# A change to a kernel

A Trainium2 kernel in Tile for eight cores. Each change is traced through the code before it is run; then its result is given, and at the end why.

## The inputs

From the reference program:

~~~python
kernel_name = 'mk_decoder_postln_d1_seqx_r4_000eb5'
~~~

The reference program's inputs, by name, type and shape, before any split over the cores:

~~~text
x: bfloat16 [1, 2048, 256]
ctx_1024: bfloat16 [1, 1601, 256]
L0_attn_Wq: bfloat16 [256, 512]
L0_attn_Wk: bfloat16 [256, 512]
L0_attn_Wv: bfloat16 [256, 512]
L0_attn_Wo: bfloat16 [512, 256]
L0_attn_bo: bfloat16 [256]
L0_xattn_Wq: bfloat16 [256, 256]
L0_xattn_bq: bfloat16 [256]
L0_xattn_Wk: bfloat16 [256, 256]
L0_xattn_bk: bfloat16 [256]
L0_xattn_Wv: bfloat16 [256, 256]
L0_xattn_bv: bfloat16 [256]
L0_xattn_Wo: bfloat16 [256, 256]
L0_xattn_bo: bfloat16 [256]
L0_ffn_gate_w: bfloat16 [16, 256]
L0_ffn_w1: bfloat16 [16, 128, 256]
L0_ffn_w3: bfloat16 [16, 128, 256]
L0_ffn_w2: bfloat16 [16, 256, 128]
L0_ffn_sw1: bfloat16 [128, 256]
L0_ffn_sw3: bfloat16 [128, 256]
L0_ffn_sw2: bfloat16 [256, 128]
~~~

## The kernel

This version passes the check below. Parts that the changes do not touch are left out, as marked.

~~~python
from concourse import bass, mybir
from concourse.masks import make_identity
BF = mybir.dt.bfloat16
F16 = mybir.dt.float16
F32 = mybir.dt.float32
I32 = mybir.dt.int32
ALU = mybir.AluOpType
ACT = mybir.ActivationFunctionType
AX = mybir.AxisListType
ENG = mybir.EngineType
GROUPS = [list(range(8))]
P = 128
NH = 16
HD = 16
NK = 1601
NCH = 13
EPS = 1e-5
SAFE_LO = 1e-25
SAFE_HI = 1e25
def input_shard_spec():
    c = ("core_a", "core_b", "hbm")
    return {
        "x": (None, c, None),
        "L0_ffn_w1": (c, None, None),
        "L0_ffn_w3": (c, None, None),
        "L0_ffn_w2": (c, None, None),
        "L0_attn_Wo": (("core_a", "core_b"), "hbm"),
    }
def kernel(tc, ins, outs):
# ... lines 30 to 40 left out
    ):
        def big(name):
            return ps_s.tile([P, 1024], F32, name=name, tag="s")
        def misc(name, shape=(P, 512), dt=F32):
            return ps_m.tile(list(shape), dt, name=name, tag="m")
        def sb(name, shape, dt):
            return cst.tile(list(shape), dt, name=name)
# ... lines 48 to 61 left out
        bias = sb("bias", [P, 3, 2], BF)
# ... lines 63 to 67 left out
        def wload(eng, dst, key):
            eng.dma_start(out=dst[:], in_=ins[key].rearrange("(a p) f -> p a f", p=P))
# ... lines 70 to 101 left out
        KVW = 2 * 192 + 2 * NH * 17
# ... lines 103 to 116 left out
        warm = sb("warm", [P, 512], BF)
# ... lines 118 to 125 left out
        def layernorm_tail(st, rs):
            mv = wk.tile([P, 2], F32, name="mv", tag="mv")
            y = wk.tile([P, 1], F32, name="y", tag="y")
            hv = wk.tile([P, 1], F32, name="hv", tag="hv")
            nc.vector.bn_aggr(mv[rs, :], st[rs, :])
            nc.vector.tensor_scalar(hv[rs, :], mv[rs, 1:2], EPS, None, ALU.add)
            nc.gpsimd.tensor_tensor(y[rs, :], hv[rs, :], mhalf[rs, 0:1], ALU.pow)
            return mv, y
        def layernorm_parts(src, rs):
            st = wk.tile([P, 6], F32, name="st", tag="st")
            nc.vector.bn_stats(st[rs, :], src)
            return layernorm_tail(st, rs)
# ... lines 138 to 140 left out
        for _ in range(6):
            nc.tensor.matmul(pw[:, 0:512], warm[:, 0:P], warm[:], start=True, stop=True)
        xT = sb("xT", [P, 2, 256], BF)
        pt = misc("pxT", (P, 2, 256), BF)
# ... lines 145 to 163 left out
        KTL = sb("KTL", [P, 2, 65], F16)
# ... lines 165 to 169 left out
        pcs = [ps_o.tile([P, 260], F32, name="pcA", tag="o"), ps_y.tile([P, 260], F32, name="pcB", tag="y")]
# ... lines 171 to 185 left out
        with tc.collective(replica_groups=GROUPS, shared_outs=[ca[:]], sems=1) as cc:
            (recv,) = cc.sems
            cc.remote_dma_broadcast_einops(ca[:], cx[:].rearrange("p j d f -> p (j d) f"), remote_sem=recv, rearrange="R p S f -> S p R f")
            cc.wait_inc(recv, 16, acquire=[ca[:]])
        pk2 = misc("pk2", (P, 2, 256))
        for hf in range(2):
# ... lines 192 to 200 left out
        KVg = cst.tile([P, 8, KVW], F16, name="KVg", tag="KVg")
        KTg = KVg[:, :, 0:384].rearrange("p r (h f) -> p r h f", h=2)
        vg = KVg[:, :, 384:KVW].rearrange("p r (u h e) -> p r u h e", u=2, h=NH)
        eq = cst.tile([P, 2, 512], F32, name="eq", tag="eq")
        qn = sb("qn", [P, 2, 512], F16)
        qT = sb("qT", [P, 4, 256], F16)
        NDEN = 49
        den = sb("den", [P, NDEN], F32)
# ... lines 209 to 216 left out
        def eqv(t):
            return eq[:, t, :].rearrange("p (h d) -> p h d", h=8)
        def qsum(t):
            nc.vector.tensor_reduce(sq[:, t, :], eqv(t), AX.X, ALU.add)
            nc.vector.reciprocal(rq[:, t, :], sq[:, t, :])
        def qmul(t):
            nc.vector.tensor_tensor(qn[:, t, :].rearrange("p (h d) -> p h d", h=8), eqv(t),
                                    rq[:, t, :].unsqueeze(2).to_broadcast([P, 8, 64]), ALU.mult)
        def qtrans(t):
            pt = misc("pqT", (P, 4, P), F16)
            for j in range(4):
                nc.tensor.transpose(pt[:, j, :], qn[:, t, j * P:(j + 1) * P], ident16[:])
            nc.scalar.copy(qT[:, :, t * P:(t + 1) * P], pt[:])
# ... lines 230 to 246 left out
        rs = sb("rs", [P, 1], F32)
        g16 = sb("g16", [P, P], F16)
        qsum(0)
        nc.vector.tensor_reduce(cs[:], ca[:].rearrange("p r f -> p f r"), AX.X, ALU.add)
        nc.vector.reciprocal(rs[:], cs[:, 64:65])
        qmul(0)
        pG = misc("pG")
# ... lines 254 to 257 left out
        Gall = sb("Gall", [P, 8, P], F16)
        with tc.collective(replica_groups=GROUPS, shared_outs=[Gall[:]], sems=1) as cc:
            (recv,) = cc.sems
            cc.remote_dma_broadcast_einops(Gall[:], g16[:], remote_sem=recv, repeat="R p f -> S p R f")
            cc.wait_inc(recv, 16, acquire=[Gall[:]])
        with tc.collective(replica_groups=GROUPS, shared_outs=[KVg[:]], sems=1) as cc:
            (recv,) = cc.sems
            cc.remote_dma_broadcast_einops(KVg[:], kvm[:], remote_sem=recv, repeat="R p f -> S p R f")
            cc.wait_inc(recv, 16, acquire=[KVg[:]])
        nc.gpsimd.tensor_copy(den[:, 48:49], cs[:, 64:65])
        bvb = sb("bvb", [P, 2], BF)
        crow = sb("crow", [1, 256], BF)
# ... lines 270 to 273 left out
        KB = sb("KB", [P, 2, 4, P], F16)
        vB = sb("vB", [P, 4, NH, 17], F16)
        def warmup(tile, c, w=512):
            for _ in range(c):
                nc.tensor.matmul(tile[:, 0:w], warm[:, 0:P], warm[:, 0:w], start=True, stop=True)
        pwd = big("pwarm2")
        ptl = misc("ptl", (P, 2, P), BF)
# ... lines 281 to 288 left out
        for t in range(2):
            pa = (ps_o, ps_y)[t].tile([P, 256], F32, name="pa%d" % t, tag="oy"[t])
            nc.tensor.matmul(pa[:], ident[:], xs[:, t, :], start=True, stop=False)
            nc.tensor.matmul(pa[:], ones[0:1, :], bob[0:1, :], start=False, stop=False)
            pas.append(pa)
        qtrans(1)
        x1 = sb("x1", [P, 2, 256], F32)
        x16 = sb("x16", [P, 2, 256], F16)
        x1T = sb("x1T", [P, 2, 2, P], F16)
        QT = sb("QT", [P, 2, 2, P], F16)
        Qm = cst.tile([P, 4, 2, 8, 64], F16, name="Qm", tag="Qm")
        def attn1(t):
            for j in range(4):
                nc.tensor.matmul(pas[t][:], qT[:, j, t * P:(t + 1) * P],
                                 Gall[:, 2 * j:2 * j + 2, :].rearrange("p r f -> p (r f)"), start=False, stop=j == 3)
        def post1c(t):
            pt = misc("px1T", (P, 2, P), F16)
            for a in range(2):
                nc.tensor.transpose(pt[:, a, :], x16[:, t, a * P:(a + 1) * P], ident16[:])
            nc.vector.tensor_copy(x1T[:, t, :, :], pt[:])
        def qproj(t):
            pq = misc("pQT")
            for hf in range(2):
                for a in range(2):
                    nc.tensor.matmul(pq[:, hf * P:(hf + 1) * P], wxq[:, a, hf * P:(hf + 1) * P], x1T[:, t, a, :], start=a == 0, stop=a == 1)
            for hf in range(2):
                nc.vector.tensor_scalar(QT[:, t, hf, :], pq[:, hf * P:(hf + 1) * P], biasf[:, 0, hf:hf + 1], None, ALU.add)
        def qmask(i, eng):
            t, u = divmod(i, 2)
            for hf in range(2):
                eng.tensor_tensor(Qm[:, i, hf, :, :], mask[:], QT[:, t, hf, u * 64:(u + 1) * 64].unsqueeze(1).to_broadcast([P, 8, 64]), ALU.mult)
        def xapply(t, mv, y):
            nc.vector.tensor_scalar(x1[:, t, :], pas[t][:], mv[:, 0:1], y[:], ALU.subtract, ALU.mult)
            nc.gpsimd.tensor_tensor(x1[:, t, :], x1[:, t, :], crb[:], ALU.add)
        attn1(0)
        attn1(1)
# ... lines 325 to 332 left out
        for hf in range(2):
            nc.scalar.activation(KTL[:, hf, :], pl[:, hf * 65:hf * 65 + 65], ACT.Identity, bias=biasf[:, 1, hf:hf + 1])
        nc.scalar.copy(vL[0:65, :, 0:16], pl[0:65, 256:512].rearrange("p (h d) -> p h d", d=HD))
        pr = misc("pr")
        for a in range(2):
            nc.tensor.matmul(pr[0:1, 0:256], bvb[:, a:a + 1], wxo[:, a, :], start=a == 0, stop=a == 1)
        nc.vector.tensor_tensor(crow[:], pr[0:1, 0:256], bxo[:], ALU.add)
        warmup(pwd, 5)
        nc.vector.tensor_scalar(x16[:, 0, :], pas[0][:], mva[:, 0:1], ya[:], ALU.subtract, ALU.mult)
        post1c(0)
# ... lines 343 to 347 left out
        QT1 = sb("QT1", [P, P], F16)
        nc.vector.tensor_scalar(QT[:, 0, 0, :], pq0[:], biasf[:, 0, 0:1], None, ALU.add)
        nc.scalar.activation(QT1[:], pq1[:], ACT.Identity, bias=biasf[:, 0, 1:2])
        for hf, q in enumerate((QT[:, 0, 0, 0:64], QT1[:, 0:64])):
            nc.vector.tensor_tensor(Qm[:, 0, hf, :, :], mask[:], q.unsqueeze(1).to_broadcast([P, 8, 64]), ALU.mult)
        nc.gpsimd.tensor_copy(QT[:, 0, 1, :], QT1[:])
        prb = misc("prb")
# ... lines 355 to 361 left out
        for u in range(2):
            us = slice(u * 64, u * 64 + 64)
            nc.gpsimd.tensor_copy(vB[us], vg[us].rearrange("p (i w) u h e -> p i w u h e", w=2)[:, :, u, 1, :, :])
        with tc.collective(replica_groups=GROUPS, shared_outs=[wall[:]], sems=1) as cc:
            (recv,) = cc.sems
            cc.remote_dma_broadcast_einops(wall[:], wmine[:].rearrange("p e f -> p (e f)"), remote_sem=recv, repeat="R p f -> S p R f")
            cc.wait_inc(recv, 16, acquire=[wall[:]])
        def prep_gen():
            qmask(1, nc.gpsimd)
# ... lines 371 to 383 left out
            nc.vector.tensor_copy(identf[:], ident[:])
            pt = misc("pg", (P, 2, 16), BF)
            for a in range(2):
                nc.tensor.transpose(pt[:, a, :], gwn[:, a * P:(a + 1) * P], ident[0:16, 0:16])
# ... lines 388 to 390 left out
            yield
            with tc.collective(replica_groups=GROUPS, shared_outs=[xwall[:]], sems=1) as cc:
                (recv,) = cc.sems
                cc.remote_dma_broadcast_einops(xwall[:], xw[:], remote_sem=recv, repeat="R p f -> S p R f")
                cc.wait_inc(recv, 16, acquire=[xwall[:]])
        ob = sb("ob", [P, 2, 256], F16)
        S2 = den[:, 16:48].rearrange("p (i h) -> p i h", i=4)
        def extract(i, acc):
            t, u = divmod(i, 2)
            us = slice(u * 64, u * 64 + 64)
            rc = S2[:, i, :]
            nc.vector.reciprocal(rc[0:64, :], acc[0:64, :, 16])
            nc.vector.reciprocal(rc[64:128, :], acc[64:128, :, 33])
            obv = ob[:, t, :].rearrange("p (j h d) -> p j h d", h=2, d=HD)
            for h in range(2):
                hs = slice(h * 64, h * 64 + 64)
                nc.vector.tensor_tensor(obv[us, :, h, :], acc[hs, :, 17 * h:17 * h + 16],
                                        rc[hs, :].unsqueeze(2).to_broadcast([64, 8, HD]), ALU.mult)
        yfree = {"free": True}
        uses = []
        def wt(e):
            return wall[:, e // 2, (e % 2) * 768:(e % 2) * 768 + 768] if e < 16 else wsh[:, :]
        def moe_gen(t, p0, p1, name, sink, ne=2, state=None):
            rs = slice(p0, p1)
            n = p1 - p0
            state = {} if state is None else state
            yield
            pt = misc("poT", (P, 2, n), F16)
            for a in range(2):
                nc.tensor.transpose(pt[:, a, :], ob[rs, t, a * P:(a + 1) * P], ident16[rs, rs])
            obT = wk.tile([P, 2, n], F16, name="obT" + name, tag="obT")
            nc.vector.tensor_copy(obT[:], pt[:])
            yield
            yield
            pa = misc("pa2")
            for a in range(2):
                nc.tensor.matmul(pa[rs, 0:256], obT[:, a, :], wxo[:, a, :], start=a == 0, stop=a == 1)
            r2 = wk.tile([P, 256], F32, name="r2", tag="r" + name)
            nc.vector.tensor_tensor(r2[rs, :], pa[rs, 0:256], x1[rs, t, :], ALU.add)
            mv, y = layernorm_parts(r2[rs, :], rs)
            yield
            yield
            yield
            yield
            x2 = wk.tile([P, 256], F32, name="x2", tag="x2")
# ... lines 436 to 441 left out
            x2Tf = wk.tile([P, 2, n], F32, name="x2Tf" + name, tag="x2Tf")
            nc.vector.tensor_copy(x2Tf[:], pt[:])
            x2T = wk.tile([P, 2, n], F16, name="x2T" + name, tag="x2T")
            nc.gpsimd.tensor_copy(x2T[:], x2Tf[:])
            yield
            yield
            pg = misc("pgl")
            for a in range(2):
                nc.tensor.matmul(pg[rs, 0:16], x2Tf[:, a, :], gT[:, a, :], start=a == 0, stop=a == 1)
            lg = wk.tile([P, 16], F32, name="lg", tag="lg")
            nc.vector.tensor_copy(lg[rs, :], pg[rs, 0:16])
            m8 = wk.tile([P, 8], F32, name="m8", tag="m8")
            nc.vector.max(m8[rs, :], lg[rs, :])
            nm = wk.tile([P, 1], F32, name="nm", tag="nm")
            nc.vector.tensor_scalar(nm[rs, :], m8[rs, 0:1], -1.0, None, ALU.mult)
            nc.vector.memset(m8[rs, 4:8], 3.0e38)
            rep = wk.tile([P, 16], F32, name="rep", tag="rep")
            nc.vector.match_replace(rep[rs, :], m8[rs, :], lg[rs, :], -3.0e38)
            groups = [list(range(e, min(e + ne, 17))) for e in range(0, 17, ne)]
            G = len(groups)
            w = ne * n
            hs, ths = {}, {}
            sl = wk.tile([P, 17, n], BF, name="sl", tag="sl")
            Bs = wk.tile([P, 16, n], F16, name="Bs" + name, tag="Bs")
            cw = wk.tile([P, 16], F16, name="cw", tag="cw")
            def hmm(g):
                ph = misc("ph")
                for i, e in enumerate(groups[g]):
                    W = wt(e)
                    for k in range(2):
                        for a in range(2):
                            nc.tensor.matmul(ph[:, k * w + i * n:k * w + (i + 1) * n], W[:, k * 256 + a * P:k * 256 + (a + 1) * P],
                                             x2T[:, a, :], start=a == 0, stop=a == 1)
                hs[g] = ph
            def tanh(g):
                m = len(groups[g]) * n
                ths[g] = wk.tile([P, 256], BF, name="th", tag="th")
                nc.scalar.activation(ths[g][:, 0:m], hs[g][:, 0:m], ACT.Tanh, scale=0.5)
            def flat(tile, g):
                return tile[:, groups[g][0]:groups[g][-1] + 1, :].rearrange("p e q -> p (e q)")
            def act(g):
                m = len(groups[g]) * n
                nc.vector.scalar_tensor_tensor(flat(sl, g), ths[g][:, 0:m], 1.0, hs[g][:, 0:m], ALU.add, ALU.mult)
                nc.vector.tensor_tensor(flat(sl, g), flat(sl, g), hs[g][:, w:w + m], ALU.mult)
            def spread():
                pcw = ps_y.tile([16, n], F16, name="pcw", tag="y")
                nc.tensor.transpose(pcw[:], cw[rs, :], ident16[rs, rs])
                cwT = wk.tile([16, n], F16, name="cwT", tag="cwT")
                nc.vector.tensor_copy(cwT[:], pcw[:])
                uses.append(0)
                dr = nc.dram_tensor("cw_%s%d" % (name, len(uses)), [16, n], F16)
                nc.sync.dma_start(out=dr[:, :], in_=cwT[:])
                nc.sync.dma_start(out=Bs[:].rearrange("p e q -> p (e q)"),
                                  in_=dr[:, :].rearrange("e q -> (e q)").rearrange("(o f) -> o f", o=1).to_broadcast([P, 16 * n]))
            hmm(0)
            yield
            for g in range(G):
                if g == 1:
                    el = wk.tile([P, 16], F32, name="el", tag="el")
                    nc.scalar.activation(el[rs, :], lg[rs, :], ACT.Exp, bias=nm[rs, :])
                tanh(g)
                yield
                if g == 1:
                    s4 = wk.tile([P, 1], F32, name="s4", tag="s4")
                    sel = wk.tile([P, 16], F32, name="sel", tag="sel")
                    nc.vector.scalar_tensor_tensor(sel[rs, :], rep[rs, :], -2.9e38, el[rs, :], ALU.is_le, ALU.mult, accum_out=s4[rs, :])
                    nc.vector.reciprocal(s4[rs, :], s4[rs, :])
                    nc.vector.tensor_scalar(cw[rs, :], sel[rs, :], s4[rs, :], None, ALU.mult)
                act(g)
                if g + 1 < G:
                    hmm(g + 1)
                if g == 2:
                    while not yfree["free"]:
                        yield
                        yield
                    spread()
                yield
            for _ in range(3 if ne > 2 else 0):
                yield
                yield
            yfree["free"] = False
            py = ps_y.tile([P, 256], F32, name="py", tag="y")
            pyT = py[:, 0:2 * n].rearrange("p (a q) -> p a q", a=2)
            quads = [list(range(e, min(e + 4, 17))) for e in range(0, 17, 4)]
            for c in range(len(quads) + 1):
                yield
                if c > 0:
                    for e in quads[c - 1]:
                        for a in range(2):
# ... lines 531 to 533 left out
                    v = sl[:, 4 * c:4 * c + 4, :]
                    nc.vector.tensor_tensor(v, v, Bs[:, 4 * c:4 * c + 4, :], ALU.mult)
                yield
            yT = wk.tile([P, 2, n], BF, name="yT" + name, tag="yT")
            nc.scalar.copy(yT[:], pyT)
            yfree["free"] = True
            state["py_free"] = True
            yield
            yield
            pz = misc("pz", (P, 256), BF)
            for a in range(2):
                nc.tensor.transpose(pz[0:n, a * P:(a + 1) * P], yT[:, a, :], ident[:])
            state["pz"] = True
            yield
            r3 = wk.tile([P, 256], F32, name="r3", tag="r" + name)
            nc.vector.tensor_tensor(r3[rs, :], pz[0:n, 0:256], x2[rs, :], ALU.add)
            st = wk.tile([P, 6], F32, name="st3", tag="st")
            nc.vector.bn_stats(st[rs, :], r3[rs, :])
            yield
# ... lines 553 to 555 left out
            yo = wk.tile([P, 256], BF, name="yo", tag="yo")
# ... lines 557 to 559 left out
        def moe_tail(t, p0, p1, name, sink):
            rs = slice(p0, p1)
            n = p1 - p0
            pt = misc("poT", (P, 2, n), F16)
            for a in range(2):
                nc.tensor.transpose(pt[:, a, :], ob[rs, t, a * P:(a + 1) * P], ident16[rs, rs])
            obT = w1.tile([P, 2, n], F16, name="obT" + name, tag="obT")
            nc.vector.tensor_copy(obT[:], pt[:])
            pa = big("pa2")
            nc.tensor.matmul(pa[rs, 0:256], identf[rs, rs], x1[rs, t, :], start=True, stop=False)
            yield
            for a in range(2):
                nc.tensor.matmul(pa[rs, 0:256], obT[:, a, :], wxo[:, a, :], start=False, stop=a == 1)
            mv, y = layernorm_parts(pa[rs, 0:256], rs)
            yield
            warmup(ps_o.tile([P, 512], F32, name="pwarm3", tag="o"), 5)
            x2 = w1.tile([P, 256], F32, name="x2", tag="x2")
            nc.vector.tensor_scalar(x2[rs, :], pa[rs, 0:256], mv[rs, 0:1], y[rs, :], ALU.subtract, ALU.mult)
            pt = misc("px2T", (P, 2, n))
            for a in range(2):
                nc.tensor.transpose(pt[:, a, :], x2[rs, a * P:(a + 1) * P], identf[rs, rs])
            yield
            x2Tf = w1.tile([P, 2, n], F32, name="x2Tf" + name, tag="x2Tf")
            nc.vector.tensor_copy(x2Tf[:], pt[:])
            x2T = w1.tile([P, 2, n], F16, name="x2T" + name, tag="x2T")
            nc.scalar.copy(x2T[:], pt[:])
            pg = misc("pgl")
            for a in range(2):
                nc.tensor.matmul(pg[rs, 0:16], x2Tf[:, a, :], gT[:, a, :], start=a == 0, stop=a == 1)
            yield
            lg = pg[rs, 0:16]
            m8 = w1.tile([P, 8], F32, name="m8", tag="m8")
            nc.vector.max(m8[rs, :], lg)
            nm = w1.tile([P, 1], F32, name="nm", tag="nm")
            nc.vector.tensor_scalar(nm[rs, :], m8[rs, 0:1], -1.0, None, ALU.mult)
            nc.vector.memset(m8[rs, 4:8], 3.0e38)
            rep = w1.tile([P, 16], F32, name="rep", tag="rep")
            yield
            nc.vector.match_replace(rep[rs, :], m8[rs, :], lg, -3.0e38)
            el = w1.tile([P, 16], F32, name="el", tag="el")
            nc.scalar.activation(el[rs, :], lg, ACT.Exp, bias=nm[rs, :])
            groups = [list(range(8)), [16], list(range(8, 12)), list(range(12, 16))]
            phs = [big("phA"), ps_o.tile([P, 256], F32, name="phS", tag="o"), None, None]
            phs[2] = phs[3] = big("phB")
            off1 = [0, 0, 0, 512]
            off3 = [512, n, 256, 768]
            def hmm(g):
                for i, e in enumerate(groups[g]):
                    W = wt(e)
                    for k, o in enumerate((off1[g], off3[g])):
                        for a in range(2):
                            nc.tensor.matmul(phs[g][:, o + i * n:o + (i + 1) * n], W[:, k * 256 + a * P:k * 256 + (a + 1) * P],
                                             x2T[:, a, :], start=a == 0, stop=a == 1)
            def cols(g):
                return len(groups[g]) * n
            ths = {}
            def tanh(g):
                m = cols(g)
                ths[g] = w1.tile([P, m], BF, name="tht%d" % g, tag="tht%d" % g)
                nc.scalar.activation(ths[g][:], phs[g][:, off1[g]:off1[g] + m], ACT.Tanh, scale=0.5)
            hmm(0)
            hmm(1)
            cw = w1.tile([P, 17], F16, name="cw", tag="cwt")
            s4 = w1.tile([P, 1], F32, name="s4", tag="s4")
            rs4 = w1.tile([P, 1], F32, name="rs4", tag="rs4")
            nc.vector.scalar_tensor_tensor(cw[rs, 0:16], rep[rs, :], -2.9e38, el[rs, :], ALU.is_le, ALU.mult, accum_out=s4[rs, :])
            nc.vector.tensor_copy(cw[rs, 16:17], s4[rs, :])
            tanh(0)
            tanh(1)
            hmm(2)
            yield
            pbs = [misc("pbA"), misc("pbB")]
            Bs = w1.tile([P, 17, n], F16, name="Bs" + name, tag="Bst")
            for e in list(range(8)) + [16] + list(range(8, 16)):
                dst = pbs[e // 8][:, (e % 8) * n:(e % 8 + 1) * n] if e < 16 else phs[1][:, 128:128 + n]
                nc.tensor.matmul(dst, cw[rs, e:e + 1].to_broadcast([n, P]), ident16[rs, rs], start=True, stop=True)
            hmm(3)
            nc.scalar.copy(Bs[:, 0:8, :].rearrange("p e q -> p (e q)"), pbs[0][:])
            nc.scalar.copy(Bs[:, 16, :], phs[1][:, 128:128 + n])
            tanh(2)
            nc.scalar.copy(Bs[:, 8:16, :].rearrange("p e q -> p (e q)"), pbs[1][:])
            tanh(3)
            py = ps_y.tile([P, 256], F32, name="py", tag="y")
            sls = [w1.tile([P, cols(g)], BF, name="slt%d" % g, tag="slt%d" % g) for g in range(4)]
            acs = [w1.tile([P, cols(g)], BF, name="act%d" % g, tag="act%d" % g) for g in range(4)]
            def dve(stage, g):
                if stage == 0:
                    nc.vector.scalar_tensor_tensor(sls[g][:], ths[g][:], 1.0, phs[g][:, off1[g]:off1[g] + cols(g)], ALU.add, ALU.mult)
                elif stage == 1:
                    nc.vector.tensor_tensor(sls[g][:], sls[g][:], phs[g][:, off3[g]:off3[g] + cols(g)], ALU.mult)
                else:
                    e0 = groups[g][0]
                    nc.vector.tensor_tensor(acs[g][:], sls[g][:], Bs[:, e0:e0 + len(groups[g]), :].rearrange("p e q -> p (e q)"), ALU.mult)
                    for i, e in enumerate(groups[g]):
                        nc.tensor.matmul(py[rs, :], acs[g][:, i * n:(i + 1) * n], wt(e)[:, 512:768], start=e == 0, stop=e == 15)
            for stage, g in ((0, 0), (0, 1), (1, 0), (1, 1), (0, 2), (2, 0), (2, 1), (1, 2), (0, 3), (2, 2), (1, 3)):
                dve(stage, g)
            nc.vector.reciprocal(rs4[rs, :], s4[rs, :])
            dve(2, 3)
            yield
            r3 = w1.tile([P, 256], F32, name="r3", tag="r" + name)
            nc.vector.scalar_tensor_tensor(r3[rs, :], py[rs, :], rs4[rs, :], x2[rs, :], ALU.mult, ALU.add)
            mv, y = layernorm_parts(r3[rs, :], rs)
            yield
            yo = w1.tile([P, 256], BF, name="yo", tag="yo")
            nc.vector.tensor_scalar(yo[rs, :], r3[rs, :], mv[rs, 0:1], y[rs, :], ALU.subtract, ALU.mult)
            sink(t, rs, name, yo)
            yield
        oview = out[0].rearrange("(r p t) c -> p r t c", r=8, t=2)
        yalls = [sb("yall%d" % t, [P, 8, 256], BF) for t in range(2)]
        def gather_out(t, rs, name, yo):
            yall = yalls[t]
            with tc.collective(replica_groups=GROUPS, shared_outs=[yall[rs]], sems=1) as cc:
                (recv,) = cc.sems
                cc.remote_dma_broadcast_einops(yall[rs], yo[rs, :], remote_sem=recv, repeat="R p f -> S p R f")
                cc.wait_inc(recv, 16, acquire=[yall[rs]])
            nc.sync.dma_start(out=oview[rs, :, t, :], in_=yall[rs])
        ORDER = [12] + list(range(12))
        units = [(i, j) for i in range(4) for j in ORDER]
        def kl(j, hf):
            if j < 8:
                return KTg[:, j, hf, 0:P]
            if j < 12:
                return KB[:, hf, j - 8, :]
            return KTL[:, hf, :]
        def vr(j, q):
            v = vg[:, j, 0, 2 * q:2 * q + 2, :] if j < 8 else vB[:, j - 8, 2 * q:2 * q + 2, :] if j < 12 else vL[0:65, 2 * q:2 * q + 2, :]
            return v.rearrange("p h e -> p (h e)")
        pes = {}
        accs = {}
        def score(k):
            i, j = units[k]
            n = P if j < 12 else 65
            ps = big("sc")
            for hf in range(2):
                nc.tensor.matmul(ps[0:n, hf * 512:(hf + 1) * 512], kl(j, hf),
                                 Qm[:, i, hf, :, :].rearrange("p h q -> p (h q)"), start=True, stop=True)
            pe = pp.tile([P, NH, 64], BF, name="pe", tag="pe")
            nc.scalar.activation(pe[0:n].rearrange("p h q -> p (h q)"), ps[0:n, :], ACT.Exp, scale=0.25)
            pes[k] = pe
        def pvmm(k):
            i, j = units[k]
            n = P if j < 12 else 65
            if j == ORDER[0]:
                accs[i] = ps_o.tile([P, 8, 34], F32, name="acc", tag="o")
            for q in range(8):
                nc.tensor.matmul(accs[i][:, q, :], pes[k][0:n, 2 * q:2 * q + 2, :].rearrange("p h q -> p (h q)"),
                                 vr(j, q),
                                 start=(j == ORDER[0] and q == 0), stop=j == ORDER[-1], skip_group_check=True)
        prep = prep_gen()
        bg = []
        def step(gs):
            for g in list(gs):
                try:
                    next(g)
                except StopIteration:
                    if g in bg:
                        bg.remove(g)
        state = {"py_free": False}
        N = len(units)
        score(0)
        score(1)
        for k in range(N):
            step(bg)
            if k + 2 < N:
                score(k + 2)
            pvmm(k)
            i, j = units[k]
            if j == ORDER[-1]:
                extract(i, accs[i])
            if k == N - 1:
                tail = moe_tail(1, 64, 128, "t", gather_out)
                next(tail)
            step(bg)
            step([prep])
            if j == ORDER[-1]:
                if i < 3:
                    bg.append(moe_gen(i // 2, (i % 2) * 64, (i % 2) * 64 + 64, "ab"[i % 2], gather_out, ne=2 if i < 2 else 4, state=state if i == 2 else None))
        next(tail)
        okg = sb("okg", [P, NDEN], F32)
        cnt = sb("cnt", [P, 2], F32)
        cntall = sb("cntall", [P, 8, 2], F32)
        bad = sb("bad", [1, 1], I32)
        nc.vector.tensor_scalar(okg[:], den[:], SAFE_LO, None, ALU.is_ge)
        nc.vector.scalar_tensor_tensor(okg[:], den[:], SAFE_HI, okg[:], ALU.is_le, ALU.mult)
        nc.vector.tensor_reduce(cnt[:], okg[:].unsqueeze(1).to_broadcast([P, 2, NDEN]), AX.X, ALU.add)
        with tc.collective(replica_groups=GROUPS, shared_outs=[cntall[:]], sems=1) as cc:
            (recv,) = cc.sems
            cc.remote_dma_broadcast_einops(cntall[:], cnt[:], remote_sem=recv, repeat="R p f -> S p R f")
            cc.wait_inc(recv, 16, acquire=[cntall[:]])
        while not state["py_free"]:
            step(bg)
        for _ in tail:
            step(bg)
            step(bg)
        while bg:
            step(bg)
        pb = misc("pbad")
        nc.tensor.matmul(pb[0:1, 0:16], onesf[:, 0:1], cntall[:].rearrange("p r f -> p (r f)"), start=True, stop=True)
        tot = wk.tile([1, 1], F32, name="tot", tag="tot")
        nc.vector.tensor_reduce(tot[:], pb[0:1, 0:16], AX.X, ALU.add)
        nc.vector.tensor_scalar(bad[:], tot[:], float(2 * 8 * P * NDEN) - 0.5, None, ALU.is_lt)
        vbad = nc.values_load(bad[0:1, 0:1], min_val=0, max_val=1)
        man.__exit__(None, None, None)
        def exact():
            def fb(name, shape, dt=F32):
                return cst.tile(list(shape), dt, name="fb_" + name)
# ... lines 767 to 770 left out
            xTa = cst.tile([P, 2, 16, P], BF, name="fb_xTa", tag="Qm")
# ... lines 772 to 778 left out
            V32 = cst.tile([P, NCH, 256], F32, name="fb_V32", tag="KVg")
            for j in range(NCH):
                n = P if j < 12 else 65
                cf = wk.tile([P, 256], BF, name="fcf", tag="yo")
                if n < P:
# ... lines 784 to 788 left out
                cfT = wk.tile([P, 2, P], BF, name="fcfT", tag="th")
# ... lines 790 to 794 left out
                for hf in range(2):
                    nc.vector.tensor_scalar(K32[:, hf, j, :], pk[:, hf * P:(hf + 1) * P], biasf[:, 1, hf:hf + 1], None, ALU.add)
                pv = misc("fV")
                for a in range(2):
                    nc.tensor.matmul(pv[:, 0:256], cfT[:, a, :], wxv[:, a, :], start=a == 0, stop=a == 1)
                nc.vector.tensor_copy(V32[:, j, :], pv[:, 0:256])
            G32 = cst.tile([P, 4, 256], F32, name="fb_G32", tag="eq")
# ... lines 802 to 806 left out
            for j in range(4):
                js = slice(j * P, (j + 1) * P)
                for g in range(4):
# ... lines 810 to 812 left out
                    nc.vector.tensor_copy(kT[:, g * 512:(g + 1) * 512], pk[:])
                nc.vector.tensor_reduce(kst[:, 0:1], kT[:], AX.X, ALU.max)
                nc.vector.tensor_scalar(kst[:, 1:2], kst[:, 0:1], -1.0, None, ALU.mult)
                nc.scalar.activation(kT[:], kT[:], ACT.Exp, bias=kst[:, 1:2])
                nc.vector.tensor_reduce(kst[:, 2:3], kT[:], AX.X, ALU.add)
                nc.vector.reciprocal(kst[:, 3:4], kst[:, 2:3])
                pcx = ps_o.tile([P, P], F32, name="fpc", tag="o")
                for i in range(16):
# ... lines 821 to 824 left out
                    ev = wk.tile([P, 2 * P], F32, name="fev", tag="r")
# ... lines 826 to 828 left out
                nc.vector.tensor_copy(wo32[:].rearrange("p (w f) -> p w f", w=2), xwall[:, 2 * j:2 * j + 2, 512:640])
                pg = misc("fg")
                for h in range(2):
                    hs = slice(h * 64, h * 64 + 64)
                    nc.tensor.matmul(pg[hs, 0:256], c32[hs, hs], wo32[hs, :], start=True, stop=True)
                nc.vector.tensor_scalar(G32[:, j, :], pg[:, 0:256], kst[:, 3:4], 0.125, ALU.mult, ALU.mult)
            xbf = fb("xbf", [P, 256], BF)
            x32 = fb("x32", [P, 256])
# ... lines 837 to 847 left out
            ALLR = slice(0, P)
            with tc.For_i(0, 8, 1) as r:
                for t in range(2):
                    nc.vector.tensor_copy(xbf[:], xwall[:, bass.ds(r, 1), t * 256:(t + 1) * 256].rearrange("p o c -> p (o c)"))
                    nc.vector.tensor_tensor(x32[:], xbf[:], bob[:], ALU.add)
                    pt = misc("fxi", (P, 2, P), BF)
                    for a in range(2):
# ... lines 855 to 859 left out
                    pqv = pq[:].rearrange("p (h d) -> p h d", h=8)
                    nc.vector.tensor_reduce(qst[:, 0, :], pqv, AX.X, ALU.max)
                    nc.vector.tensor_tensor(q32[:], pqv, qst[:, 0, :].unsqueeze(2).to_broadcast([P, 8, 64]), ALU.subtract)
                    nc.scalar.activation(q32[:], q32[:], ACT.Exp)
                    nc.vector.tensor_reduce(qst[:, 1, :], q32[:], AX.X, ALU.add)
                    nc.vector.reciprocal(qst[:, 2, :], qst[:, 1, :])
                    nc.vector.tensor_tensor(q32[:], q32[:], qst[:, 2, :].unsqueeze(2).to_broadcast([P, 8, 64]), ALU.mult)
                    pt = misc("fqT", (P, 4, P))
                    for j in range(4):
                        nc.tensor.transpose(pt[:, j, :], q32[:, 2 * j:2 * j + 2, :].rearrange("p h d -> p (h d)"), identf[:])
                    nc.vector.tensor_copy(qT32[:], pt[:])
                    pa = misc("fa")
                    for j in range(4):
                        nc.tensor.matmul(pa[:, 0:256], qT32[:, j, :], G32[:, j, :], start=j == 0, stop=j == 3)
                    r1 = wk.tile([P, 256], F32, name="fr1", tag="r")
                    nc.vector.tensor_tensor(r1[:], pa[:, 0:256], x32[:], ALU.add)
                    mv, y = layernorm_parts(r1[:], ALLR)
                    nc.vector.tensor_scalar(x1f[:], r1[:], mv[:, 0:1], y[:], ALU.subtract, ALU.mult)
                    nc.vector.tensor_tensor(x1[:, t, :], x1f[:], crb[:], ALU.add)
                    pt = misc("fx1", (P, 2, P))
                    for a in range(2):
# ... lines 881 to 886 left out
                    for hf in range(2):
                        nc.vector.tensor_scalar(QT32[:, hf, :], pq[:, hf, :], biasf[:, 0, hf:hf + 1], None, ALU.add)
                    for h in range(NH):
                        hf = h // 8
                        nc.vector.tensor_scalar(Qh[:], QT32[:, hf, :], maskc[:, h % 8:h % 8 + 1], None, ALU.mult)
                        s0, s1 = big("fs0"), big("fs1")
                        for c in range(2):
                            nc.tensor.matmul(s0[:, c * 512:(c + 1) * 512], Qh[:], K32f[:, hf, c * 512:(c + 1) * 512], start=True, stop=True)
                        nc.tensor.matmul(s1[:, 0:512], Qh[:], K32f[:, hf, 1024:1536], start=True, stop=True)
                        nc.tensor.matmul(s1[:, 512:577], Qh[:], K32f[:, hf, 1536:1601], start=True, stop=True)
                        nc.vector.tensor_reduce(hst[:, 0:1], s0[:], AX.X, ALU.max)
                        nc.vector.tensor_reduce(hst[:, 1:2], s1[:, 0:577], AX.X, ALU.max)
                        nc.vector.tensor_tensor(hst[:, 2:3], hst[:, 0:1], hst[:, 1:2], ALU.max)
                        nc.vector.tensor_scalar(hst[:, 3:4], hst[:, 2:3], -0.25, None, ALU.mult)
                        nc.scalar.activation(pf[:, 0:1024], s0[:], ACT.Exp, bias=hst[:, 3:4], scale=0.25)
                        nc.scalar.activation(pf[:, 1024:1601], s1[:, 0:577], ACT.Exp, bias=hst[:, 3:4], scale=0.25)
                        nc.vector.tensor_reduce(hst[:, 4:5], pf[:, 0:1601], AX.X, ALU.add)
                        nc.vector.reciprocal(hst[:, 5:6], hst[:, 4:5])
                        po = ps_o.tile([P, HD], F32, name="fpo", tag="o")
                        for g in range(4):
                            w = 4 if g < 3 else 1
                            n = P if g < 3 else 65
                            pt = misc("fp", (P, 4, P))
                            for c in range(w):
                                j = 4 * g + c
                                nc.tensor.transpose(pt[0:n, c, :], pf[:, j * P:j * P + n], identf[:])
                            pT = wk.tile([P, 4, P], F32, name="fpT", tag="fpT")
                            nc.vector.tensor_copy(pT[0:n, 0:w, :], pt[0:n, 0:w, :])
                            for c in range(w):
                                j = 4 * g + c
                                nc.tensor.matmul(po[:], pT[0:n, c, :], V32[0:n, j, h * HD:(h + 1) * HD], start=j == 0, stop=j == NCH - 1)
                        nc.vector.tensor_scalar(ob[:, t, h * HD:(h + 1) * HD], po[:], hst[:, 5:6], None, ALU.mult)
                    def store(t, rs, name, yo):
                        nc.sync.dma_start(out=oview[rs, bass.ds(r, 1), t, :].rearrange("p o c -> p (o c)"), in_=yo[rs, :])
# ... lines 921 to 926 left out
~~~

## The check

Each version is built for the chip and then run in the instruction-level simulator with its race detector on. The run must end, and the outputs must be finite and agree with the reference within bounds. A version can fail by a data race, a semaphore race, a deadlock, NaN or inf, wrong values, a read of memory that it has not written, or a refusal by the build. The simulator fills memory that was never written with NaN and refuses most reads of bytes that still belong to an earlier tile. Tile gives a tile its slot at its first write; tiles of one tag take their slots in the order in which the code first writes them, while other ready work may be reordered; a deadlock over slots is found when the kernel is built.

## Change 1, to the kernel above

~~~diff
--- before.py
+++ after.py
@@ -410,19 +410,23 @@
         uses = []
         def wt(e):
             return wall[:, e // 2, (e % 2) * 768:(e % 2) * 768 + 768] if e < 16 else wsh[:, :]
+        def spare(name, shape=(P, 512), dt=F32):
+            if yfree["free"]:
+                return ps_y.tile(list(shape), dt, name=name, tag="y")
+            return misc(name, shape, dt)
         def moe_gen(t, p0, p1, name, sink, ne=2, state=None):
             rs = slice(p0, p1)
             n = p1 - p0
             state = {} if state is None else state
             yield
-            pt = misc("poT", (P, 2, n), F16)
+            pt = spare("poT", (P, 2, n), F16)
             for a in range(2):
                 nc.tensor.transpose(pt[:, a, :], ob[rs, t, a * P:(a + 1) * P], ident16[rs, rs])
             obT = wk.tile([P, 2, n], F16, name="obT" + name, tag="obT")
             nc.vector.tensor_copy(obT[:], pt[:])
             yield
             yield
-            pa = misc("pa2")
+            pa = spare("pa2")
             for a in range(2):
                 nc.tensor.matmul(pa[rs, 0:256], obT[:, a, :], wxo[:, a, :], start=a == 0, stop=a == 1)
             r2 = wk.tile([P, 256], F32, name="r2", tag="r" + name)
@@ -493,6 +497,8 @@
                 nc.sync.dma_start(out=dr[:, :], in_=cwT[:])
                 nc.sync.dma_start(out=Bs[:].rearrange("p e q -> p (e q)"),
                                   in_=dr[:, :].rearrange("e q -> (e q)").rearrange("(o f) -> o f", o=1).to_broadcast([P, 16 * n]))
+            yield
+            yield
             hmm(0)
             yield
             for g in range(G):
@@ -516,9 +522,6 @@
                         yield
                     spread()
                 yield
-            for _ in range(3 if ne > 2 else 0):
-                yield
-                yield
             yfree["free"] = False
             py = ps_y.tile([P, 256], F32, name="py", tag="y")
             pyT = py[:, 0:2 * n].rearrange("p (a q) -> p a q", a=2)
@@ -540,7 +543,7 @@
             state["py_free"] = True
             yield
             yield
-            pz = misc("pz", (P, 256), BF)
+            pz = spare("pz", (P, 256), BF)
             for a in range(2):
                 nc.tensor.transpose(pz[0:n, a * P:(a + 1) * P], yT[:, a, :], ident[:])
             state["pz"] = True
@@ -572,7 +575,6 @@
                 nc.tensor.matmul(pa[rs, 0:256], obT[:, a, :], wxo[:, a, :], start=False, stop=a == 1)
             mv, y = layernorm_parts(pa[rs, 0:256], rs)
             yield
-            warmup(ps_o.tile([P, 512], F32, name="pwarm3", tag="o"), 5)
             x2 = w1.tile([P, 256], F32, name="x2", tag="x2")
             nc.vector.tensor_scalar(x2[rs, :], pa[rs, 0:256], mv[rs, 0:1], y[rs, :], ALU.subtract, ALU.mult)
             pt = misc("px2T", (P, 2, n))
@@ -586,18 +588,6 @@
             pg = misc("pgl")
             for a in range(2):
                 nc.tensor.matmul(pg[rs, 0:16], x2Tf[:, a, :], gT[:, a, :], start=a == 0, stop=a == 1)
-            yield
-            lg = pg[rs, 0:16]
-            m8 = w1.tile([P, 8], F32, name="m8", tag="m8")
-            nc.vector.max(m8[rs, :], lg)
-            nm = w1.tile([P, 1], F32, name="nm", tag="nm")
-            nc.vector.tensor_scalar(nm[rs, :], m8[rs, 0:1], -1.0, None, ALU.mult)
-            nc.vector.memset(m8[rs, 4:8], 3.0e38)
-            rep = w1.tile([P, 16], F32, name="rep", tag="rep")
-            yield
-            nc.vector.match_replace(rep[rs, :], m8[rs, :], lg, -3.0e38)
-            el = w1.tile([P, 16], F32, name="el", tag="el")
-            nc.scalar.activation(el[rs, :], lg, ACT.Exp, bias=nm[rs, :])
             groups = [list(range(8)), [16], list(range(8, 12)), list(range(12, 16))]
             phs = [big("phA"), ps_o.tile([P, 256], F32, name="phS", tag="o"), None, None]
             phs[2] = phs[3] = big("phB")
@@ -612,49 +602,63 @@
                                              x2T[:, a, :], start=a == 0, stop=a == 1)
             def cols(g):
                 return len(groups[g]) * n
-            ths = {}
-            def tanh(g):
-                m = cols(g)
-                ths[g] = w1.tile([P, m], BF, name="tht%d" % g, tag="tht%d" % g)
-                nc.scalar.activation(ths[g][:], phs[g][:, off1[g]:off1[g] + m], ACT.Tanh, scale=0.5)
+            sls = [w1.tile([P, cols(g)], BF, name="slt%d" % g, tag="slt%d" % g) for g in range(4)]
+            acs = [w1.tile([P, cols(g)], BF, name="act%d" % g, tag="act%d" % g) for g in range(4)]
+            def silu(g):
+                nc.scalar.activation(sls[g][:], phs[g][:, off1[g]:off1[g] + cols(g)], ACT.Silu)
             hmm(0)
-            hmm(1)
+            yield
+            lg = w1.tile([P, 16], F32, name="lg", tag="lg")
+            m8 = w1.tile([P, 8], F32, name="m8", tag="m8")
+            nm = w1.tile([P, 1], F32, name="nm", tag="nm")
+            rep = w1.tile([P, 16], F32, name="rep", tag="rep")
+            th = w1.tile([P, 16], F32, name="th", tag="th")
+            el = w1.tile([P, 16], F32, name="el", tag="el")
             cw = w1.tile([P, 17], F16, name="cw", tag="cwt")
             s4 = w1.tile([P, 1], F32, name="s4", tag="s4")
             rs4 = w1.tile([P, 1], F32, name="rs4", tag="rs4")
+            nc.vector.max(m8[rs, :], pg[rs, 0:16])
+            nc.vector.tensor_scalar(nm[rs, :], m8[rs, 0:1], -0.5, None, ALU.mult)
+            nc.vector.tensor_copy(lg[rs, :], pg[rs, 0:16])
+            nc.vector.memset(m8[rs, 4:8], 3.0e38)
+            nc.vector.match_replace(rep[rs, :], m8[rs, :], lg[rs, :], -3.0e38)
+            nc.scalar.activation(th[rs, :], lg[rs, :], ACT.Tanh, bias=nm[rs, :], scale=0.5)
+            silu(0)
+            hmm(1)
+            hmm(2)
+            silu(1)
+            yield
+            nc.vector.tensor_scalar(el[rs, :], th[rs, :], -1.0, 1.0, ALU.mult, ALU.add)
+            nc.vector.reciprocal(el[rs, :], el[rs, :])
+            nc.vector.scalar_tensor_tensor(el[rs, :], th[rs, :], 1.0, el[rs, :], ALU.add, ALU.mult)
             nc.vector.scalar_tensor_tensor(cw[rs, 0:16], rep[rs, :], -2.9e38, el[rs, :], ALU.is_le, ALU.mult, accum_out=s4[rs, :])
             nc.vector.tensor_copy(cw[rs, 16:17], s4[rs, :])
-            tanh(0)
-            tanh(1)
-            hmm(2)
-            yield
+            hmm(3)
+            silu(2)
             pbs = [misc("pbA"), misc("pbB")]
             Bs = w1.tile([P, 17, n], F16, name="Bs" + name, tag="Bst")
             for e in list(range(8)) + [16] + list(range(8, 16)):
                 dst = pbs[e // 8][:, (e % 8) * n:(e % 8 + 1) * n] if e < 16 else phs[1][:, 128:128 + n]
                 nc.tensor.matmul(dst, cw[rs, e:e + 1].to_broadcast([n, P]), ident16[rs, rs], start=True, stop=True)
-            hmm(3)
             nc.scalar.copy(Bs[:, 0:8, :].rearrange("p e q -> p (e q)"), pbs[0][:])
             nc.scalar.copy(Bs[:, 16, :], phs[1][:, 128:128 + n])
-            tanh(2)
+            silu(3)
             nc.scalar.copy(Bs[:, 8:16, :].rearrange("p e q -> p (e q)"), pbs[1][:])
-            tanh(3)
             py = ps_y.tile([P, 256], F32, name="py", tag="y")
-            sls = [w1.tile([P, cols(g)], BF, name="slt%d" % g, tag="slt%d" % g) for g in range(4)]
-            acs = [w1.tile([P, cols(g)], BF, name="act%d" % g, tag="act%d" % g) for g in range(4)]
             def dve(stage, g):
-                if stage == 0:
-                    nc.vector.scalar_tensor_tensor(sls[g][:], ths[g][:], 1.0, phs[g][:, off1[g]:off1[g] + cols(g)], ALU.add, ALU.mult)
-                elif stage == 1:
+                if stage == 1:
                     nc.vector.tensor_tensor(sls[g][:], sls[g][:], phs[g][:, off3[g]:off3[g] + cols(g)], ALU.mult)
                 else:
                     e0 = groups[g][0]
                     nc.vector.tensor_tensor(acs[g][:], sls[g][:], Bs[:, e0:e0 + len(groups[g]), :].rearrange("p e q -> p (e q)"), ALU.mult)
                     for i, e in enumerate(groups[g]):
                         nc.tensor.matmul(py[rs, :], acs[g][:, i * n:(i + 1) * n], wt(e)[:, 512:768], start=e == 0, stop=e == 15)
-            for stage, g in ((0, 0), (0, 1), (1, 0), (1, 1), (0, 2), (2, 0), (2, 1), (1, 2), (0, 3), (2, 2), (1, 3)):
+            for stage, g in ((1, 0), (1, 1), (1, 2), (2, 0), (2, 1), (2, 2), (1, 3)):
                 dve(stage, g)
-            nc.vector.reciprocal(rs4[rs, :], s4[rs, :])
+                if (stage, g) == (1, 1):
+                    yield
+            nc.vector.tensor_scalar(rs4[rs, :], s4[rs, :], 0.5, None, ALU.mult)
+            nc.vector.reciprocal(rs4[rs, :], rs4[rs, :])
             dve(2, 3)
             yield
             r3 = w1.tile([P, 256], F32, name="r3", tag="r" + name)
@@ -734,26 +738,41 @@
             step([prep])
             if j == ORDER[-1]:
                 if i < 3:
-                    bg.append(moe_gen(i // 2, (i % 2) * 64, (i % 2) * 64 + 64, "ab"[i % 2], gather_out, ne=2 if i < 2 else 4, state=state if i == 2 else None))
-        next(tail)
+                    bg.append(moe_gen(i // 2, (i % 2) * 64, (i % 2) * 64 + 64, "ab"[i % 2], gather_out, ne=2 if i < 2 else 3, state=state if i == 2 else None))
+        dummy = w1.tile([P, 1], F32, name="dummy", tag="dummy")
+        nc.scalar.activation(dummy[:], warm[:, 0:1], ACT.Silu)
+        def flags():
+            nc.vector.tensor_scalar(okg[:], den[:], SAFE_LO, None, ALU.is_ge)
+            nc.vector.scalar_tensor_tensor(okg[:], den[:], SAFE_HI, okg[:], ALU.is_le, ALU.mult)
+            nc.vector.tensor_reduce(cnt[:], okg[:].unsqueeze(1).to_broadcast([P, 2, NDEN]), AX.X, ALU.add)
+            with tc.collective(replica_groups=GROUPS, shared_outs=[cntall[:]], sems=1) as cc:
+                (recv,) = cc.sems
+                cc.remote_dma_broadcast_einops(cntall[:], cnt[:], remote_sem=recv, repeat="R p f -> S p R f")
+                cc.wait_inc(recv, 16, acquire=[cntall[:]])
+        def bgs(c):
+            for _ in range(2 * c):
+                step(bg)
         okg = sb("okg", [P, NDEN], F32)
         cnt = sb("cnt", [P, 2], F32)
         cntall = sb("cntall", [P, 8, 2], F32)
         bad = sb("bad", [1, 1], I32)
-        nc.vector.tensor_scalar(okg[:], den[:], SAFE_LO, None, ALU.is_ge)
-        nc.vector.scalar_tensor_tensor(okg[:], den[:], SAFE_HI, okg[:], ALU.is_le, ALU.mult)
-        nc.vector.tensor_reduce(cnt[:], okg[:].unsqueeze(1).to_broadcast([P, 2, NDEN]), AX.X, ALU.add)
-        with tc.collective(replica_groups=GROUPS, shared_outs=[cntall[:]], sems=1) as cc:
-            (recv,) = cc.sems
-            cc.remote_dma_broadcast_einops(cntall[:], cnt[:], remote_sem=recv, repeat="R p f -> S p R f")
-            cc.wait_inc(recv, 16, acquire=[cntall[:]])
-        while not state["py_free"]:
+        next(tail)
+        bgs(3)
+        next(tail)
+        bgs(1)
+        next(tail)
+        flags()
+        bgs(2)
+        next(tail)
+        while "pz" not in state:
+            step(bg)
+        step(bg)
+        step(bg)
+        next(tail)
+        while bg:
             step(bg)
         for _ in tail:
-            step(bg)
-            step(bg)
-        while bg:
-            step(bg)
+            pass
         pb = misc("pbad")
         nc.tensor.matmul(pb[0:1, 0:16], onesf[:, 0:1], cntall[:].rearrange("p r f -> p (r f)"), start=True, stop=True)
         tot = wk.tile([1, 1], F32, name="tot", tag="tot")
~~~

### Trace

1. The hunks in order.
 - `spare`: a `[P,512]` F32 or smaller tile from `ps_y` tag "y" while `yfree["free"]`, otherwise from `ps_m` tag "m". Used for `poT`, `pa2` and `pz` in `moe_gen`.
 - Two yields added before `hmm(0)`; the six yields for `ne > 2` removed.
 - `moe_tail`: `pwarm3` (tag "o") removed; the tanh form becomes `ACT.Silu` written into `sls`; the router exp becomes a tanh identity; `hmm` and yields move; `tht*` tags go; `lg` and `th` are added in `w1`; `rs4` is doubled.
 - Driver: `ne` goes from 4 to 3 for the third unit; `dummy` Silu; `flags()` and `bgs`; a new interleaving of `tail` and `bg`.

2. Does `ne=3` fit? Groups are 0-2, 3-5, ..., 15-16, so G=6. With n=64, w=192, and the last column of `ph` is 192+192=384 of 512. `th` is `[P,256]` and m is at most 192. The last group has m=128 and reads `hs[g][:, 192:320]`, exactly what `hmm` wrote for k=1. `quads` does not depend on `ne`. This closes.

3. Call numbers of `moe_gen`, from the printed yields (it is partly left out, so hidden yields could shift all units alike). Calls: `poT` 2, `pa2` 4, `hmm(0)` 12. With `ne=2`, G=9: `spread` 18, `py` 31, `yT` 43, `pz` 45, `r3` 46. With `ne=3`: `spread` 18, `py` 25, `yT` 37, `pz` 39, `r3` 40. Each key unit takes 13 trips with two `step(bg)`, 26 calls, so a generator's call c meets its predecessor's call 26+c.

4. Can `spare` take the "y" slot while a `py` holds it? Unit 1's `poT` and `pa2` meet unit 0's calls 28 and 30, before `yfree["free"] = False` at 31. Each is read in the call that writes it: `obT` by `tensor_copy(obT[:], pt[:])`, `r2` by the add. If the flag were False, `return misc(name, shape, dt)` would be taken. Unit 1's `spread` (18) meets call 44, after the release at 43. Had it come earlier, its `while not yfree["free"]` loop would have waited.

5. `pz` is the exception: it is written at call 45 and read by `r3` at 46, with `yfree` still True. Could another "y" tile come between, and is that a cycle? Such a tile's first write would need the slot held by `pz`, so it waits for `r3`. `r3` reads only `pz` and `x2`, neither of which depends on the newcomer, so the wait ends. Overwriting is not possible, because Tile's release of `pz` depends on all its accessors.

6. `py` is taken without testing the flag. Unit 2 does so at call 25, which meets unit 1's call 51; unit 1's `yT` was at 43, equal to unit 2's call 17. Dropping six yields and adding two groups moves this from call 26 (old numbering) to 25, still behind it. Equal hidden yields in the common prefix add to both sides. Even an overlap would be a wait for one slot, whose holder does not depend on the waiter.

7. `pas[1]` also carries tag "y", from `(ps_o, ps_y)[t]`. Its last read is not printed (prep_gen is partly left out). `poT` of unit 0 comes after k=12, and a late read of `pas[1]` would not depend on `poT`, so it would delay rather than block.

8. Tail resumptions. The loop's `next(tail)` stops after the `identf` matmul. The second does `wxo` and layernorm; the third `x2` and transposes; the fourth `pgl` and `hmm(0)`; the fifth ends after `silu(1)`; the sixth ends inside the `dve` loop at `(1, 1)`. Three yields remain for `for _ in tail: pass`, so no `StopIteration` arises. Unit 2 is at call 26 when the loop ends; `bgs(3)`, `bgs(1)`, `bgs(2)` take it to 38; `while "pz" not in state` runs call 39 and two steps more. `state["pz"] = True` belongs to the dict handed to i==2, so this loop ends.

9. The tail's `py` is created before `while bg`, but first written by `dve(2, 0)` after it, and Tile gives the slot at first write. By then unit 2's `py` and `pz` have had all their reads issued. This closes.

10. Tags "s", "o" and "m". `phA` is written at `hmm(0)`; `phB` at `hmm(2)` may wait for `pa2`, whose last reads (`layernorm_parts`, `x2`) are earlier and independent. `phS` follows `acc`, read by `extract`. `pgl` now lives across `flags()` and `bgs(2)`; its readers `max` and `tensor_copy(lg...)` need nothing from later misc tiles. `pbA` and `pbB` are read by ScalarE copies that need no third tile.

11. `phS` columns: `hmm(1)` writes 0:128, the shared weight broadcast 128:192 with `start=True`. The Trainium skill's PSUM page says that clears bits and not data, so finished columns stay readable; same-bank accesses of two engines are ordered by Tile. `phB` uses 0 and 256 for group 2, 512 and 768 for group 3: two banks.

12. Router algebra: `nm` = -0.5·max, so `th` = tanh((lg-max)/2). `el` becomes 1-th, is inverted, and is multiplied by 1+th: (1+th)/(1-th) = exp(lg-max). Since th ≤ 0, 1-th lies in [1,2] and cannot be zero. `nm` reads `m8[rs, 0:1]` before the memset of 4:8. `lg` is an F32 copy, so `match_replace` still finds the top four.

13. Is a factor of two lost? Before, (tanh(h/2)+1)·h = 2·silu(h), scaled by 1/s4. Now silu(h), scaled by 1/(0.5·s4). The shared expert's weight s4 sits in the same sum. The products agree.

14. Operands: Silu is listed on the skill's ScalarE page, PSUM in and SBUF out. `dummy` reads `warm`, which earlier matmuls already read. Each `sls[g]` is written by `silu(g)` before `(1, g)`; `silu(2)` and `silu(3)` are issued in resumption six. `Bs` is complete before `(2, 0)`. Matmul order into `py` is e=0 first and e=15 last.

15. `flags()` closes over `okg`, `cnt` and `cntall`, bound before the call, and runs after the last `extract` filled `den`. Collective order stays flags, unit 2's gather, tail gather, identical on all cores. `cntall` is read by `pb` afterwards, under `acquire`.

16. No fault found. The riskiest new access is `pz` in the single "y" slot across a yield, closed for unit 2 and the tail by step 9's order: `r3` reads it before the tail's `py` is first written. Residual doubt lies in the left-out parts of moe_gen and in Silu's support. A pass is forecast.

Verdict before the run: it passes the check (chance of passing: 80 in 100).

### Result

The version passed the check.

## Why change 1 passed

A near version deadlocked:

~~~text
concourse.bass_interp.DeadlockException: Deadlock detected!
Tile pz_2030 (needed by I-2031, InstMatmult from kernel.py::548) is waiting for a slot of tag 'y' of pool 'ps_y' (bufs=1); all of that tag's slots are held by py_2002.
If the tiles on a line above must be live at the same time, raise bufs= for their tag or give some of them another tag.
Core 0, ins I-2032, InstMatmult from kernel.py::548 deadlocked waiting for instruction I-2031, InstMatmult from kernel.py::548 to start in instruction I-2032
Core 0, ins I-2034, InstTensorTensor from kernel.py::552 deadlocked waiting for instruction I-2032, InstMatmult from kernel.py::548 to complete in instruction I-2034
[cut]
~~~

From that version to this one:

~~~diff
--- before.py
+++ after.py
@@ -656,4 +656,6 @@
             for stage, g in ((1, 0), (1, 1), (1, 2), (2, 0), (2, 1), (2, 2), (1, 3)):
                 dve(stage, g)
+                if (stage, g) == (1, 1):
+                    yield
             nc.vector.tensor_scalar(rs4[rs, :], s4[rs, :], 0.5, None, ALU.mult)
             nc.vector.reciprocal(rs4[rs, :], rs4[rs, :])
@@ -763,8 +765,9 @@
         bgs(2)
         next(tail)
-        while not state["py_free"]:
+        while "pz" not in state:
             step(bg)
+        step(bg)
+        step(bg)
         next(tail)
-        step(bg)
         while bg:
             step(bg)
~~~

The weak place is tag "y" of `ps_y`, which has one slot (`bufs=1` in the message). Unit 2's `pz` and the tail's `py` both use it.

In the near version the sixth `next(tail)` ran all eight `dve` calls, with no stop after (1, 1), so the tail's `py` was written first. The loop `while not state["py_free"]` was, by the printed yields, already satisfied: unit 2 stood at call 38, and `py_free` is set at call 37. A `step(bg)` after that `next(tail)` reached `pz`, while `yfree["free"]` was True because only `moe_gen` clears it.

`pz_2030` then waited for `py_2002`, the tail's: the 27 instructions from `dve(1, 0)` to `dve(2, 3)` fill the ids 2003 to 2029 exactly. The reader that frees it, the tail's `r3`, is written only after `while bg`. The message shows unit 2's add, I-2034, waiting on I-2032. The tail's `r3` likely stands behind it on VectorE; the message is cut before that link.

Here `while "pz" not in state` and two steps issue `pz` (call 39) and its read (call 40) before the sixth `next(tail)`. The new `yield` after (1, 1) then stops that resumption before `dve(2, 0)`, the tail's first write to `py`, so that write comes only after `while bg`. The deciding rule, slots given in order of first write, is Tile's, and the message confirms the held slot.

The trace in hindsight. The forecast was right. Step 9 decided it: the tail's `py` is first written after `while bg`, when unit 2's `pz` has been read. Step 8's counts support it: 26 calls, then 12 more to 38, and `pz` at 39.

Step 6 is false at "adding two groups" and "from call 26 (old numbering) to 25". Going from `ne=4` to `ne=3` raises G from 5 to 6, one group. The old call was 27: the loop began at 11, took 10 calls, then six yields. Its conclusion stands.

Step 5 tested only a newcomer waiting for `pz`, not `pz` waiting for the tail's `py`; step 9 supplied that. The rule in steps 5, 6 and 7, that a wait ends if the holder's reader needs nothing from the waiter, is false as a general rule: in the near version the tail's `r3` needs no data from `pz`, yet the wait did not end. Where the engines issue in written order, as under this kernel's `tc.manual_schedule`, the place of that reader in the code and in its engine's queue counts too. Steps 3 and 7 rested on left-out lines. The pass shows that those lines do no harm in the simulator and that it runs Silu; it does not confirm the exact call numbers, and a chip was not run.

To carry over. When generators are interleaved by hand and a tile moves to a one-slot tag, check in write order that each holder's last reader is issued before the next tile's first write, testing the pair in both directions.
